# A change to a kernel

A Trainium2 kernel in raw Bass. Each change is traced through the code before it is run; then its result is given, and at the end why.

## The inputs

The reference program's inputs, by name, type and shape:

~~~text
dense_ctx: float32 [512, 16]
ids: int32 [512, 27]
tbl_0: float32 [1250, 128]
tbl_1: float32 [1000, 128]
tbl_2: float32 [12500, 128]
tbl_3: float32 [1250, 128]
tbl_4: float32 [125000, 128]
tbl_5: float32 [1000, 128]
tbl_6: float32 [12500, 128]
tbl_7: float32 [1000, 128]
tbl_8: float32 [1000, 128]
tbl_9: float32 [1250, 128]
tbl_10: float32 [1000, 128]
tbl_11: float32 [12500, 128]
tbl_12: float32 [12500, 128]
tbl_13: float32 [12500, 128]
tbl_14: float32 [12500, 128]
tbl_15: float32 [1250, 128]
tbl_16: float32 [1000, 128]
tbl_17: float32 [1000, 128]
tbl_18: float32 [1250, 128]
tbl_19: float32 [12500, 128]
tbl_20: float32 [12500, 128]
tbl_21: float32 [1250, 128]
tbl_22: float32 [1250, 128]
tbl_23: float32 [1250, 128]
tbl_24: float32 [1250, 128]
tbl_25: float32 [1000, 128]
tbl_26: float32 [1250, 128]
W_top1: float32 [367, 512]
b_top1: float32 [512]
W_top2: float32 [512, 256]
b_top2: float32 [256]
W_top3: float32 [256, 1]
~~~

## The kernel

This version passes the check below. Lines that stand in the diff are not repeated here, as marked.

~~~python
from contextlib import ExitStack
import concourse.bass as bass
import concourse.mybir as mybir
import numpy as np
FP32 = mybir.dt.float32
FP32R = mybir.dt.float32r
INT32 = mybir.dt.int32
ALU = mybir.AluOpType
ACT = mybir.ActivationFunctionType
P = 128
BATCH = 512
DIM = 128
ROWS = [1250, 1000, 12500, 1250, 125000, 1000, 12500, 1000, 1000, 1250, 1000, 12500, 12500, 12500,
        12500, 1250, 1000, 1000, 1250, 12500, 12500, 1250, 1250, 1250, 1250, 1000, 1250]
NF = len(ROWS)
DENSE = 16
# ... lines 17 to 23 stand in the diff
CHUNKS = [ROWS[f] // CHUNK for f in SELECTED]
MAX_CHUNKS = max(CHUNKS)
FIRST_CHUNK = [sum(CHUNKS[:k]) for k in range(NS + 1)]
FIRST_ONEHOT = [FIRST_CHUNK[k] - k for k in range(NS + 1)]
CHUNK_OF = [FIRST_CHUNK[k] + c for k in range(NS) for c in range(CHUNKS[k] - 1)]
SIZES = sorted(set(CHUNKS))
PER_BANK = 4
LOOKUP_GROUPS = [list(range(g, min(g + PER_BANK, NL))) for g in range(0, NL, PER_BANK)]
# ... lines 32 to 77 stand in the diff
    def add(*steps):
        for step in steps:
            if step[0] == "gram" and step[2] == 0:
                while lookups and lookups[0][1] <= step[1]:
                    order.append(lookups.pop(0))
            order.append(step)
    def add_lookups():
        order.append(lookups.pop(0))
    for k in range(NS):
        add(("select", k))
# ... lines 88 to 102 stand in the diff
def tower(nc, dense, ids, ids_rows, tables, w1, b1, w2, b2, w3, out):
# ... lines 104 to 139 stand in the diff
        ids_in = sem("ids_in")
        gathered = [[sem(f"gathered_{t}_{g}") for g in range(NG)] for t in range(TILES)]
        table_in = [sem(f"table_in_{r}") for r in range(RAW_RING)]
        ids_all_in = [sem(f"ids_all_in_{r}") for r in range(IDS_RING)]
        w_in = sem("w_in")
        dense_in = [sem(f"dense_in_{t}") for t in range(2)]
# ... lines 146 to 151 stand in the diff
        negated = sem("negated")
        onehot_done = sem("onehot_done")
        distance_done = sem("distance_done")
        last_done = sem("last_done")
        chunk_used = sem("chunk_used")
        transposed = sem("transposed")
        lookups_read = sem("lookups_read")
        selected_read = sem("selected_read")
# ... lines 160 to 165 stand in the diff
        featsT_done = sem("featsT_done")
        l1_full = sem("l1_full")
        h1_done = sem("h1_done")
        l2_full = sem("l2_full")
        h2_done = sem("h2_done")
# ... lines 171 to 181 stand in the diff
            def load_selected(k):
                f, n = SELECTED[k], CHUNKS[k]
                if k >= IDS_RING:
                    sp.wait_ge(onehot_done, FIRST_ONEHOT[k - IDS_RING + 1])
                    sp.wait_ge(distance_done, k - IDS_RING + 1)
                sp.dma_start(ids_all[:, k % IDS_RING, :],
                             ids_rows[f:f + 1, :].broadcast_to([CHUNK, BATCH])).then_inc(ids_all_in[k % IDS_RING], 16)
                if k < BY_SCALAR:
                    return
                if k >= RAW_RING:
                    sp.wait_ge(hi_done, k - RAW_RING + 1)
# ... lines 193 to 204 stand in the diff
                if t >= 2:
                    sp.wait_ge(featsT_full, t - 1)
                sp.dma_start(feats[:, t % 2, NPAIRS:FEATURES], dense[t * P:(t + 1) * P, :]).then_inc(dense_in[t % 2], 16)
            load_dense(0)
# ... lines 209 to 214 stand in the diff
            sp.dma_start(out.rearrange("n o -> o n"), y_sb[:, :]).then_inc(out_done, 16)
            sp.wait_ge(out_done, 16)
        @block.gpsimd
        def _(pool):
            for n, chunks in enumerate(SIZES):
# ... lines 220 to 239 stand in the diff
                n, r = CHUNKS[k], k % TABLE_RING
# ... lines 241 to 256 stand in the diff
            for k in range(BY_SCALAR):
                f, n = SELECTED[k], CHUNKS[k]
                act.dma_start(raw[:, k, 0:n * DIM], tables[f].rearrange("(p c) d -> p (c d)", c=n)).then_inc(table_in[k], 16)
# ... lines 260 to 274 stand in the diff
            for n, chunks in enumerate(SIZES):
                act.activation(minus_last[:, n:n + 1], number[:, n, chunks - 1:chunks], ACT.Copy,
                               scale=-1.0).then_inc(negated, 1)
            act.wait_ge(negated, len(SIZES))
            select_last(0)
            for step in SCHEDULE:
                if step[0] == "select":
                    if step[1] + 1 < NS:
                        select_last(step[1] + 1)
                    read_selected(step[1])
                    if step[1] + 2 < NS:
                        split_hi(step[1] + 2)
                elif step[0] == "transpose":
                    read_lookups(step[1], step[2])
                elif step[0] == "gram":
# ... lines 290 to 298 stand in the diff
                    act.wait_ge(w_in, 16 * 5)
                    if t:
                        act.wait_ge(l2_full, K3 * t)
                    for m in range(K2):
                        if m % 2 == 0:
                            act.wait_ge(l1_full, 2 * t + m // 2 + 1)
                        act.activation(h1T[:, m * P:(m + 1) * P], mlp[:, m // 2, (m % 2) * P:(m % 2 + 1) * P],
                                       ACT.Relu, bias=b1_sb[:, m:m + 1]).then_inc(h1_done, 1)
                elif step[0] == "layer2":
                    t = step[1]
                    if t:
                        act.wait_ge(l3_full, t)
                    for m in range(K3):
                        act.wait_ge(l2_full, K3 * t + m + 1)
                        act.activation(h2T[:, m * P:(m + 1) * P], mlp[:, m, 0:P], ACT.Relu,
                                       bias=b2_sb[:, m:m + 1]).then_inc(h2_done, 1)
        @block.vector
        def _(dve):
            dve.wait_ge(setup, SETUP)
            for n, chunks in enumerate(SIZES):
# ... lines 319 to 327 stand in the diff
                for c in range(CHUNKS[k] - 1):
                    n = FIRST_ONEHOT[k] + c
                    if n >= ONEHOT_RING:
                        dve.wait_ge(chunk_used, CHUNK_OF[n - ONEHOT_RING] + 1)
# ... lines 332 to 339 stand in the diff
                    if step[1] == 0:
# ... lines 341 to 374 stand in the diff
                    dve.wait_ge(featsT_full, t + 1)
                    if t:
                        dve.wait_ge(l1_full, 2 * t)
                    dve.tensor_copy(featsT[:, :], mlp[:, 0, 0:K1 * P]).then_inc(featsT_done, 1)
                elif step[0] == "layer3":
                    t = step[1]
                    dve.wait_ge(l3_full, t + 1)
                    dve.tensor_copy(y_sb[:, t * P:(t + 1) * P], mlp[0:1, 0, 0:P]).then_inc(y_done, 1)
        @block.tensor
        def _(pe):
            pe.wait_ge(setup, SETUP)
            def keep_busy(times):
                for _ in range(times):
                    pe.matmul(mlp[:, 1, 0:P], identity[:, :], identity[:, :], start=True, stop=True)
            keep_busy(WARM_UP)
            for step in SCHEDULE:
                kind, t = step[0], step[1]
                if kind == "select":
# ... lines 393 to 402 stand in the diff
                            return onehot_last[:, k % 2, :]
# ... lines 404 to 448 stand in the diff
                        pe.wait_ge(y_done, t)
# ... lines 450 to 456 stand in the diff
                        keep_busy(KEEP_BUSY)
                elif kind == "layer1":
                    pe.wait_ge(w_in, 16 * 5)
                    pe.wait_ge(featsT_done, t + 1)
                    for m in range(K2):
                        for k in range(K1):
                            last = pe.matmul(mlp[:, m // 2, (m % 2) * P:(m % 2 + 1) * P], w1_sb[:, k, m * P:(m + 1) * P],
                                             featsT[:, k * P:(k + 1) * P], start=(k == 0), stop=(k == K1 - 1))
                        if m % 2:
                            last.then_inc(l1_full, 1)
                elif kind == "layer2":
                    for m in range(K3):
                        for k in range(K2):
                            pe.wait_ge(h1_done, K2 * t + max(k + 1, 2))
                            last = pe.matmul(mlp[:, m, 0:P], w2_sb[:, k, m * P:(m + 1) * P],
                                             h1T[:, k * P:(k + 1) * P], start=(k == 0), stop=(k == K2 - 1))
                        last.then_inc(l2_full, 1)
                elif kind == "layer3":
                    for k in range(K3):
                        pe.wait_ge(h2_done, K3 * t + k + 1)
                        last = pe.matmul(mlp[0:1, 0, 0:P], w3_sb[:, k:k + 1], h2T[:, k * P:(k + 1) * P],
                                         start=(k == 0), stop=(k == K3 - 1))
                    last.then_inc(l3_full, 1)
def kernel(**inputs):
    import concourse.bacc as bacc
    from concourse.bass_utils import run_bass_kernel_spmd
    def columns(v):
        return np.ascontiguousarray(np.asarray(v).reshape(-1, P).T)
    w1 = np.asarray(inputs["W_top1"])
    w1_rows = np.zeros((K1 * P, H1), w1.dtype)
    w1_rows[:FEATURES] = w1[feature_rows()]
    ids = np.ascontiguousarray(inputs["ids"])
    arrays = {
        "in_dense": np.ascontiguousarray(inputs["dense_ctx"]),
        "in_ids": np.ascontiguousarray(ids.reshape(TILES, P, NF).transpose(1, 0, 2)),
        "in_ids_rows": np.ascontiguousarray(ids.T),
        **{f"in_tbl_{f}": np.ascontiguousarray(inputs[f"tbl_{f}"]) for f in range(NF)},
        "in_w1": w1_rows,
        "in_b1": columns(inputs["b_top1"]),
        "in_w2": np.ascontiguousarray(inputs["W_top2"]),
        "in_b2": columns(inputs["b_top2"]),
        "in_w3": columns(inputs["W_top3"]),
    }
    nc = bacc.Bacc("TRN2", target_bir_lowering=False, num_devices=1)
    dram = {name: nc.dram_tensor(name, a.shape, mybir.dt.from_np(a.dtype), kind="ExternalInput").ap()
            for name, a in arrays.items()}
    y = nc.dram_tensor("out_y", (BATCH, 1), FP32, kind="ExternalOutput").ap()
    tower(nc, dram["in_dense"], dram["in_ids"], dram["in_ids_rows"], [dram[f"in_tbl_{f}"] for f in range(NF)],
          dram["in_w1"], dram["in_b1"], dram["in_w2"], dram["in_b2"], dram["in_w3"], y)
    return run_bass_kernel_spmd(nc, [arrays], core_ids=[0]).results[0]["out_y"]
~~~

## The check

Each version is built for the chip and then run in the instruction-level simulator with its race detector on. The run must end, and the outputs must be finite and agree with the reference within bounds. A version can fail by a data race, a semaphore race, a deadlock, NaN or inf, wrong values, a read of memory that it has not written, or a refusal by the build. The simulator fills memory that was never written with NaN and refuses most reads of bytes that still belong to an earlier tile.

## Change 1, to the kernel above

~~~diff
--- before.py
+++ after.py
@@ -17,7 +17,7 @@
 H1, H2 = 512, 256
 TILES = BATCH // P
 CHUNK = 125
-SELECTED = sorted(sorted(range(NF), key=lambda f: (ROWS[f], f))[:9], key=lambda f: (ROWS[f], f))
+SELECTED = sorted(sorted(range(NF), key=lambda f: (ROWS[f], f))[:10], key=lambda f: (ROWS[f], f))
 LOOKED_UP = [f for f in range(NF) if f not in SELECTED]
 SLOTS = LOOKED_UP + SELECTED
 NS, NL = len(SELECTED), len(LOOKED_UP)
@@ -32,46 +32,67 @@
 NG = len(LOOKUP_GROUPS)
 QUAD = 32
 SIDE = P // QUAD
-USED = (SIDE - 1) * QUAD + NF
 GROUPS = P // SIDE
-STEP_GROUPS = 8
+STEP_GROUPS = 4
 STEPS = GROUPS // STEP_GROUPS
+HALF_STEPS = STEPS // 2
 WIDTH = 4
 def pack_plan():
-    copies, pairs = [], []
+    steps, pairs = [], []
     blocks = range(1, NF, WIDTH)
     for b0 in blocks:
         rows = min(WIDTH, NF - b0)
-        copies.append((b0 * QUAD, QUAD, rows, b0))
+        steps.append(("rectangle", b0, rows, b0))
         pairs += [(a, b) for b in range(b0, b0 + rows) for a in range(b0)]
     for r in range(1, WIDTH):
         inner = [b0 for b0 in blocks if b0 + r < NF]
-        copies.append(((1 + r) * QUAD + 1, WIDTH * (QUAD + 1), len(inner), r))
+        steps.append(("triangles", r, len(inner), r))
         pairs += [(b0 + x, b0 + r) for b0 in inner for x in range(r)]
-    return copies, pairs
-COPIES, PAIRS = pack_plan()
+    return steps, pairs
+def pair_views(square, kind, at, count, width):
+    if kind == "rectangle":
+        ba = square[:, at * QUAD:(at + count) * QUAD].rearrange("p (r x) -> p r x", x=QUAD)
+        ab = square[:, 0:width * QUAD].rearrange("p (x r) -> p r x", r=QUAD)
+        return ba[:, :, 0:width], ab[:, at:at + count, :]
+    diagonal = WIDTH * (QUAD + 1)
+    first = (1 + at) * QUAD + 1
+    ba = square[:, first:first + diagonal * count].rearrange("p (i y) -> p i y", y=diagonal)
+    first = QUAD + 1 + at
+    ab = square[:, first:first + diagonal * count].rearrange("p (i y) -> p i y", y=diagonal)
+    ab = ab[:, :, 0:WIDTH * QUAD].rearrange("p i (x y) -> p i x y", y=QUAD)
+    return ba[:, :, 0:width], ab[:, :, 0:width, 0]
+PACKING, PAIRS = pack_plan()
 NPAIRS = NF * (NF - 1) // 2
 FEATURES = NPAIRS + DENSE
 K1 = -(-FEATURES // P)
 K2, K3 = H1 // P, H2 // P
-WRITTEN = [sum(count * width for _, _, count, width in COPIES[:n]) for n in range(len(COPIES) + 1)]
-COPIES_OF = [min(n for n, w in enumerate(WRITTEN) if w >= min((k + 1) * P, NPAIRS)) for k in range(K1)]
-ROOM = max(first + step * count for first, step, count, _ in COPIES)
+WRITTEN = [sum(count * width for *_, count, width in PACKING[:n]) for n in range(len(PACKING) + 1)]
+PACKED_BY = [min(n for n, w in enumerate(WRITTEN) if w >= min((k + 1) * P, NPAIRS)) for k in range(K1)]
+ROOM = WIDTH * (QUAD + 1) * -(-NF // WIDTH) + 2 * QUAD + 1
 WARM_UP = 10
 KEEP_BUSY = 4
 LATE = 1
-SPREAD = [1, 1, 1, 2]
-ONEHOT_RING = 10
+SPREAD = {0: [1] * 5 + [0] * 3, 1: [1] * 5 + [0] * 3, 2: [1] * 5 + [0] * 3, 3: [0] * 8}
+MLP_AT = {1: {4: ["features"], 5: ["layer1"], 6: ["layer2"], 7: ["layer3"]},
+          2: {4: ["features"], 5: ["layer1"], 6: ["layer2"], 7: ["layer3"]},
+          3: {-1: ["features", "layer1", "layer2", "layer3"]}}
+ACT_QUADS = [2] * 8
+ONEHOT_RING = 7
 RAW_RING = 3
 TABLE_RING = 2
 BY_SCALAR = 2
 IDS_RING = 3
+ROWS_RING = 7
 def feature_rows():
     at = []
     for a, b in PAIRS:
         i, j = sorted((SLOTS[a], SLOTS[b]))
         at.append(j * (j - 1) // 2 + i)
     return at + list(range(NPAIRS, FEATURES))
+def act_blocks(n):
+    return n // STEPS * sum(ACT_QUADS) + sum(ACT_QUADS[:n % STEPS])
+def dve_blocks(n):
+    return SIDE * n - act_blocks(n)
 def schedule():
     lookups = [("transpose", t, g) for t in range(TILES) for g in range(NG)]
     order = []
@@ -88,15 +109,14 @@
         if k >= LATE:
             add_lookups()
     for t in range(TILES):
+        during = MLP_AT.get(t, {})
+        add(*[(stage, t - 1) for stage in during.get(-1, [])])
         for c in range(STEPS):
             add(("gram", t, c))
-            for _ in range(SPREAD[c]):
+            for _ in range(SPREAD[t][c]):
                 if lookups and lookups[0][1] <= t + 1:
                     add_lookups()
-            if t == TILES - 1:
-                add(*[[("features", t - 1)], [("layer1", t - 1)], [], [("layer2", t - 1), ("layer3", t - 1)]][c])
-            elif t:
-                add(("features layer1 layer2 layer3".split()[c], t - 1))
+            add(*[(stage, t - 1) for stage in during.get(c, [])])
     add(*[(stage, TILES - 1) for stage in ("features", "layer1", "layer2", "layer3")])
     return order
 SCHEDULE = schedule()
@@ -104,36 +124,41 @@
     with ExitStack() as ctx:
         def sb(name, shape, dt=FP32):
             return ctx.enter_context(nc.sbuf_tensor(name, shape, dt))
+        selecting = ExitStack()
+        def sel(name, shape, dt=FP32):
+            return selecting.enter_context(nc.sbuf_tensor(name, shape, dt))
         def ps(name, shape):
             return ctx.enter_context(nc.psum_tensor(name, shape, FP32))
         def sem(name):
             return ctx.enter_context(nc.semaphore(name))
         ids_sb = sb("ids_sb", [P, TILES, NF], INT32)
-        rows_sb = sb("rows_sb", [P, TILES, NL, DIM])
-        ids_all = sb("ids_all", [CHUNK, IDS_RING, BATCH], INT32)
-        raw = sb("raw", [CHUNK, RAW_RING, MAX_CHUNKS * DIM])
-        hi = sb("hi", [CHUNK, TABLE_RING, MAX_CHUNKS * DIM], FP32R)
-        lo = sb("lo", [CHUNK, TABLE_RING, MAX_CHUNKS * DIM], FP32R)
-        onehot = sb("onehot", [CHUNK, ONEHOT_RING, BATCH], FP32R)
-        onehot_last = sb("onehot_last", [CHUNK, 2, BATCH], FP32R)
-        distance = sb("distance", [CHUNK, BATCH])
-        number_i = sb("number_i", [CHUNK, 2, MAX_CHUNKS], INT32)
-        number = sb("number", [CHUNK, 2, MAX_CHUNKS])
-        minus_last = sb("minus_last", [CHUNK, 2])
-        embT = sb("embT", [P, TILES, GROUPS, SIDE, QUAD])
+        rows_sb = sb("rows_sb", [P, ROWS_RING, PER_BANK, DIM])
+        embT = sb("embT", [P, TILES, GROUPS, 2, SIDE, QUAD], FP32R)
         identity = sb("identity", [P, P])
-        blocks = sb("blocks", [P, GROUPS, NF])
+        zero = sb("zero", [P, 1])
+        feats = sb("feats", [P, 2, K1 * P])
+        y_sb = sb("y_sb", [1, BATCH])
+        w3_sb = sb("w3_sb", [P, K3])
+        b1_sb = sb("b1_sb", [P, K2])
+        b2_sb = sb("b2_sb", [P, K3])
+        ids_all = sel("ids_all", [CHUNK, IDS_RING, BATCH], INT32)
+        raw = sel("raw", [CHUNK, RAW_RING, MAX_CHUNKS * DIM])
+        hi = sel("hi", [CHUNK, TABLE_RING, MAX_CHUNKS * DIM], FP32R)
+        lo = sel("lo", [CHUNK, TABLE_RING, MAX_CHUNKS * DIM], FP32R)
+        onehot = sel("onehot", [CHUNK, ONEHOT_RING, BATCH], FP32R)
+        onehot_last = sel("onehot_last", [CHUNK, 2, BATCH], FP32R)
+        number_i = sel("number_i", [CHUNK, 2, MAX_CHUNKS], INT32)
+        number = sel("number", [CHUNK, 2, MAX_CHUNKS])
+        minus_last = sel("minus_last", [CHUNK, 2])
+        selecting.close()
+        w1_sb = sb("w1_sb", [P, K1, H1])
+        w2_sb = sb("w2_sb", [P, K2, H2])
+        blocks = sb("blocks", [P, GROUPS, 2, NF])
+        sums = sb("sums", [P, GROUPS, NF])
         square = sb("square", [P, ROOM])
-        feats = sb("feats", [P, 2, K1 * P])
         featsT = sb("featsT", [P, K1 * P])
         h1T = sb("h1T", [P, K2 * P])
         h2T = sb("h2T", [P, K3 * P])
-        y_sb = sb("y_sb", [1, BATCH])
-        w1_sb = sb("w1_sb", [P, K1, H1])
-        w2_sb = sb("w2_sb", [P, K2, H2])
-        w3_sb = sb("w3_sb", [P, K3])
-        b1_sb = sb("b1_sb", [P, K2])
-        b2_sb = sb("b2_sb", [P, K3])
         rowsT = ps("rowsT", [P, 2, BATCH])
         gram = ps("gram", [P, 2, 2, BATCH])
         mlp = ps("mlp", [P, 2, BATCH])
@@ -146,6 +171,7 @@
         out_done = sem("out_done")
         setup = sem("setup")
         number_done = sem("number_done")
+        low_padded = sem("low_padded")
         pad_done = sem("pad_done")
         hi_done = sem("hi_done")
         lo_done = sem("lo_done")
@@ -160,6 +186,8 @@
         gram_full = sem("gram_full")
         blocks_act = sem("blocks_act")
         blocks_dve = sem("blocks_dve")
+        lookups_low = sem("lookups_low")
+        summed = sem("summed")
         square_done = sem("square_done")
         packed = sem("packed")
         featsT_full = sem("featsT_full")
@@ -171,11 +199,10 @@
         l3_full = sem("l3_full")
         y_done = sem("y_done")
         def block_in(n, q):
-            rows = gram[q * QUAD:min((q + 1) * QUAD, USED), n % 2, :, 0:4 * SIDE * NF]
-            return rows.rearrange("p b (g m) -> p b g m", g=4)[:, :, :, q * NF:(q + 1) * NF]
+            rows = gram[q * QUAD:(q + 1) * QUAD, n % 2, :, :].rearrange("p b (g m x) -> p (b g) m x", m=2, x=P)
+            return rows[:, :, :, q * QUAD:q * QUAD + NF]
         def block_out(c, q):
-            rows = blocks[q * QUAD:min((q + 1) * QUAD, USED), c * STEP_GROUPS:(c + 1) * STEP_GROUPS, :]
-            return rows.rearrange("p (b g) f -> p b g f", b=2)
+            return blocks[q * QUAD:(q + 1) * QUAD, c * STEP_GROUPS:(c + 1) * STEP_GROUPS, :, :]
         block = ctx.enter_context(nc.Block())
         @block.sync
         def _(sp):
@@ -193,12 +220,10 @@
                     sp.wait_ge(lo_done, k - RAW_RING + 1)
                 sp.dma_start(raw[:, k % RAW_RING, 0:n * DIM],
                              tables[f].rearrange("(p c) d -> p (c d)", c=n)).then_inc(table_in[k % RAW_RING], 16)
+            sp.dma_start(ids_sb[:, :, :], ids).then_inc(ids_in, 16)
             load_selected(0)
-            sp.dma_start(ids_sb[:, :, :], ids).then_inc(ids_in, 16)
             load_selected(1)
             load_selected(2)
-            sp.dma_start(w1_sb[:, :, :], w1.rearrange("(k p) n -> p k n", p=P)).then_inc(w_in, 16)
-            sp.dma_start(w2_sb[:, :, :], w2.rearrange("(k p) n -> p k n", p=P)).then_inc(w_in, 16)
             for dst, src in ((w3_sb, w3), (b1_sb, b1), (b2_sb, b2)):
                 sp.dma_start(dst[:, :], src).then_inc(w_in, 16)
             def load_dense(t):
@@ -209,6 +234,9 @@
             load_dense(1)
             for k in range(3, NS):
                 load_selected(k)
+            sp.wait_ge(chunk_used, FIRST_CHUNK[NS])
+            sp.dma_start(w1_sb[:, :, :], w1.rearrange("(k p) n -> p k n", p=P)).then_inc(w_in, 16)
+            sp.dma_start(w2_sb[:, :, :], w2.rearrange("(k p) n -> p k n", p=P)).then_inc(w_in, 16)
             load_dense(2)
             load_dense(3)
             sp.wait_ge(y_done, TILES)
@@ -220,20 +248,26 @@
                 pool.iota(number_i[:, n, 0:chunks], pattern=[[1, chunks]], base=0,
                           channel_multiplier=chunks).then_inc(setup, 1)
             pool.memset(identity[:, :], 0.0).then_inc(setup, 1)
-            constants = len(SIZES) + 1
+            pool.memset(zero[:, :], 0.0).then_inc(setup, 1)
+            constants = len(SIZES) + 2
             pool.wait_ge(setup, constants)
             pool.affine_select(out=identity[:, :], in_=identity[:, :], compare_op=ALU.not_equal, fill=1.0,
                                base=0, pattern=[[-1, P]], channel_multiplier=1).then_inc(setup, 1)
             pool.wait_ge(ids_in, 16)
             for t in range(TILES):
                 for g, group in enumerate(LOOKUP_GROUPS):
-                    for n in group:
-                        f = LOOKED_UP[n]
+                    n = t * NG + g
+                    if n >= ROWS_RING:
+                        pool.wait_ge(transposed, n - ROWS_RING + 1)
+                    for x, slot in enumerate(group):
+                        f = LOOKED_UP[slot]
                         pool.indirect_dma_start(
-                            rows_sb[:, t, n, :], None, tables[f],
+                            rows_sb[:, n % ROWS_RING, x, :], None, tables[f],
                             bass.IndirectOffsetOnAxis(ap=ids_sb[:, t, f:f + 1], axis=0),
                         ).then_inc(gathered[t][g], 16)
-        SETUP = len(SIZES) + 2
+        SETUP = len(SIZES) + 3
+        def halves(width):
+            return (0, width // 2), (width // 2, width)
         @block.scalar
         def _(act):
             def split_hi(k):
@@ -241,16 +275,18 @@
                 act.wait_ge(table_in[k % RAW_RING], 16 * (k // RAW_RING + 1))
                 if k >= TABLE_RING:
                     act.wait_ge(chunk_used, FIRST_CHUNK[k - TABLE_RING + 1])
-                act.activation(hi[:, r, 0:n * DIM], raw[:, k % RAW_RING, 0:n * DIM], ACT.Copy).then_inc(hi_done, 1)
+                for first, last in halves(n * DIM):
+                    act.activation(hi[:, r, first:last], raw[:, k % RAW_RING, first:last], ACT.Copy).then_inc(hi_done, 1)
             def read_selected(k):
                 act.wait_ge(chunk_used, FIRST_CHUNK[k + 1])
-                act.activation(embT[:, :, :, :, NL + k].rearrange("p t g s -> p t s g"),
-                               mlp[:, k % 2, :].rearrange("p (t s g) -> p t s g", t=TILES, s=SIDE),
-                               ACT.Copy).then_inc(selected_read, 1)
+                for part in range(2):
+                    act.activation(embT[:, :, :, part, :, NL + k].rearrange("p t g s -> p t s g"),
+                                   gram[:, k % 2, part, :].rearrange("p (t s g) -> p t s g", t=TILES, s=SIDE),
+                                   ACT.Copy).then_inc(selected_read, 1)
             def read_lookups(t, g):
                 group = LOOKUP_GROUPS[g]
                 act.wait_ge(transposed, t * NG + g + 1)
-                act.activation(embT[:, t, :, :, group[0]:group[-1] + 1].rearrange("p g s f -> p f s g"),
+                act.activation(embT[:, t, :, 0, :, group[0]:group[-1] + 1].rearrange("p g s f -> p f s g"),
                                rowsT[:, (t * NG + g) % 2, 0:len(group) * P].rearrange(
                                    "p (f s g) -> p f s g", s=SIDE, g=GROUPS),
                                ACT.Copy).then_inc(lookups_read, 1)
@@ -260,15 +296,18 @@
             def select_last(k):
                 act.wait_ge(ids_all_in[k % IDS_RING], 16 * (k // IDS_RING + 1))
                 size = SIZES.index(CHUNKS[k])
-                if k:
-                    act.wait_ge(last_done, k)
-                act.activation(distance[:, :], ids_all[:, k % IDS_RING, :], ACT.Abs,
+                if k >= 2:
+                    act.wait_ge(chunk_used, FIRST_CHUNK[k - 1])
+                act.activation(onehot_last[:, k % 2, :], ids_all[:, k % IDS_RING, :], ACT.Abs,
                                bias=minus_last[:, size:size + 1]).then_inc(distance_done, 1)
                 act.wait_ge(distance_done, k + 1)
-                if k >= 2:
-                    act.wait_ge(chunk_used, FIRST_CHUNK[k - 1])
-                act.activation(onehot_last[:, k % 2, :], distance[:, :], ACT.Relu,
+                act.activation(onehot_last[:, k % 2, :], onehot_last[:, k % 2, :], ACT.Relu,
                                bias=1.0, scale=-1.0).then_inc(last_done, 1)
+            act.wait_ge(setup, SETUP)
+            for t in range(TILES):
+                pads = embT[:, t, :, 1, :, NF:QUAD]
+                act.activation(pads, zero[:, 0:1].unsqueeze(2).unsqueeze(3).broadcast_to([P, GROUPS, SIDE, QUAD - NF]),
+                               ACT.Copy).then_inc(low_padded, 1)
             split_hi(0)
             split_hi(1)
             act.wait_ge(number_done, len(SIZES))
@@ -290,9 +329,9 @@
                     _, t, c = step
                     n = t * STEPS + c
                     act.wait_ge(gram_full, n + 1)
-                    if t and c == 0:
-                        act.wait_ge(square_done, t)
-                    for q in range(SIDE // 2):
+                    if t and c % HALF_STEPS == 0:
+                        act.wait_ge(summed, 2 * (t - 1) + c // HALF_STEPS + 1)
+                    for q in range(ACT_QUADS[c]):
                         act.activation(block_out(c, q), block_in(n, q), ACT.Copy).then_inc(blocks_act, 1)
                 elif step[0] == "layer1":
                     t = step[1]
@@ -319,9 +358,10 @@
                 dve.tensor_copy(number[:, n, 0:chunks], number_i[:, n, 0:chunks]).then_inc(number_done, 1)
             def split_lo(k):
                 n, r = CHUNKS[k], k % TABLE_RING
-                dve.wait_ge(hi_done, k + 1)
-                dve.tensor_tensor(lo[:, r, 0:n * DIM], raw[:, k % RAW_RING, 0:n * DIM],
-                                  hi[:, r, 0:n * DIM], ALU.subtract).then_inc(lo_done, 1)
+                for h, (first, last) in enumerate(halves(n * DIM)):
+                    dve.wait_ge(hi_done, 2 * k + h + 1)
+                    dve.tensor_tensor(lo[:, r, first:last], raw[:, k % RAW_RING, first:last],
+                                      hi[:, r, first:last], ALU.subtract).then_inc(lo_done, 1)
             def select(k):
                 size = SIZES.index(CHUNKS[k])
                 dve.wait_ge(ids_all_in[k % IDS_RING], 16 * (k // IDS_RING + 1))
@@ -332,8 +372,9 @@
                     dve.tensor_scalar(onehot[:, n % ONEHOT_RING, :], ids_all[:, k % IDS_RING, :],
                                       number[:, size, c:c + 1], None, ALU.is_equal).then_inc(onehot_done, 1)
             dve.wait_ge(number_done, len(SIZES))
-            zeros = [blocks[P - QUAD:P, :, :], feats[:, :, FEATURES:K1 * P]]
-            zeros += [embT[:, t, :, :, NF:QUAD].rearrange("p g s f -> p (g s) f") for t in range(TILES)]
+            for t in range(TILES):
+                dve.memset(embT[:, t, :, 0, :, NF:QUAD].bitcast(FP32), 0.0).then_inc(pad_done, 1)
+            dve.memset(feats[:, :, FEATURES:K1 * P], 0.0).then_inc(pad_done, 1)
             for step in SCHEDULE:
                 if step[0] == "select":
                     select(step[1])
@@ -341,34 +382,49 @@
                         split_lo(0)
                     if step[1] + 1 < NS:
                         split_lo(step[1] + 1)
-                    if step[1] >= NS - len(zeros):
-                        dve.memset(zeros[step[1] - NS], 0.0).then_inc(pad_done, 1)
+                elif step[0] == "transpose":
+                    _, t, g = step
+                    n = t * NG + g
+                    slots = slice(LOOKUP_GROUPS[g][0], LOOKUP_GROUPS[g][-1] + 1)
+                    dve.wait_ge(lookups_read, n + 1)
+                    dve.tensor_tensor(embT[:, t, :, 1, :, slots].rearrange("p g s f -> p f s g"),
+                                      rowsT[:, n % 2, 0:len(LOOKUP_GROUPS[g]) * P].rearrange(
+                                          "p (f s g) -> p f s g", s=SIDE, g=GROUPS),
+                                      embT[:, t, :, 0, :, slots].rearrange("p g s f -> p f s g"),
+                                      ALU.subtract).then_inc(lookups_low, 1)
                 elif step[0] == "gram":
                     _, t, c = step
                     n = t * STEPS + c
-                    if n == 0:
-                        dve.wait_ge(pad_done, 2 + TILES)
                     dve.wait_ge(gram_full, n + 1)
-                    if t and c == 0:
+                    if t and c % HALF_STEPS == 0:
+                        dve.wait_ge(summed, 2 * (t - 1) + c // HALF_STEPS + 1)
+                    for q in range(ACT_QUADS[c], SIDE):
+                        dve.tensor_copy(block_out(c, q), block_in(n, q)).then_inc(blocks_dve, 1)
+                    if (c + 1) % HALF_STEPS:
+                        continue
+                    dve.wait_ge(blocks_act, act_blocks(n + 1))
+                    dve.wait_ge(blocks_dve, dve_blocks(n + 1))
+                    if t:
                         dve.wait_ge(square_done, t)
-                    for q in range(SIDE // 2, SIDE):
-                        dve.tensor_copy(block_out(c, q), block_in(n, q)).then_inc(blocks_dve, 1)
+                    half = slice((c + 1 - HALF_STEPS) * STEP_GROUPS, (c + 1) * STEP_GROUPS)
+                    dve.scalar_tensor_tensor(sums[:, half, :], blocks[:, half, 0, :], 0.5, blocks[:, half, 1, :],
+                                             ALU.mult, ALU.add).then_inc(summed, 1)
                     if c < STEPS - 1:
                         continue
-                    dve.wait_ge(blocks_act, 2 * STEPS * (t + 1))
-                    dve.wait_ge(blocks_dve, 2 * STEPS * (t + 1))
+                    dve.wait_ge(summed, 2 * (t + 1))
                     if t:
-                        dve.wait_ge(packed, len(COPIES) * t)
+                        dve.wait_ge(packed, len(PACKING) * t)
                     dve.transpose(square[:, 0:NF * QUAD].rearrange("p (j i) -> p j i", i=QUAD),
-                                  blocks[:, :, :].rearrange("p g j -> p j g")).then_inc(square_done, 1)
+                                  sums[:, :, :].rearrange("p g j -> p j g")).then_inc(square_done, 1)
                     dve.wait_ge(square_done, t + 1)
                     if t >= 2:
                         dve.wait_ge(featsT_full, t - 1)
                     at = 0
-                    for first, pitch, count, width in COPIES:
-                        src = square[:, first:first + pitch * count].rearrange("p (r x) -> p r x", x=pitch)
+                    for packing in PACKING:
+                        count, width = packing[2:]
                         dst = feats[:, t % 2, at:at + count * width].rearrange("p (r x) -> p r x", x=width)
-                        dve.tensor_copy(dst, src[:, :, 0:width]).then_inc(packed, 1)
+                        ba, ab = pair_views(square, *packing)
+                        dve.tensor_tensor(dst, ba, ab, ALU.add).then_inc(packed, 1)
                         at += count * width
                 elif step[0] == "features":
                     t = step[1]
@@ -393,10 +449,8 @@
                     k = t
                     r = k % TABLE_RING
                     n = CHUNKS[k]
-                    bank = mlp[:, k % 2, :]
                     if k >= 2:
-                        pe.wait_ge(selected_read, k - 1)
-                    pe.wait_ge(hi_done, k + 1)
+                        pe.wait_ge(selected_read, 2 * (k - 1))
                     def moving(c):
                         if c == n - 1:
                             pe.wait_ge(last_done, k + 1)
@@ -404,45 +458,46 @@
                         q = FIRST_ONEHOT[k] + c
                         pe.wait_ge(onehot_done, q + 1)
                         return onehot[:, q % ONEHOT_RING, :]
+                    def product(part, c, ones):
+                        pe.wait_ge((hi_done, lo_done)[part], 2 * k + 1 + c // (n // 2))
+                        return pe.matmul(gram[:, k % 2, part, :], (hi, lo)[part][:, r, c * DIM:(c + 1) * DIM],
+                                         ones, start=(c == 0), stop=(c == n - 1))
                     if k == 0:
                         for c in range(n):
-                            pe.matmul(bank, hi[:, r, c * DIM:(c + 1) * DIM], moving(c), start=(c == 0), stop=False)
-                        pe.wait_ge(lo_done, 1)
+                            product(0, c, moving(c))
                         for c in range(n):
-                            pe.matmul(bank, lo[:, r, c * DIM:(c + 1) * DIM], moving(c), start=False,
-                                      stop=(c == n - 1)).then_inc(chunk_used, 1)
+                            product(1, c, moving(c)).then_inc(chunk_used, 1)
                         continue
-                    pe.wait_ge(lo_done, k + 1)
                     for c in range(n):
                         ones = moving(c)
-                        pe.matmul(bank, hi[:, r, c * DIM:(c + 1) * DIM], ones, start=(c == 0), stop=False)
-                        pe.matmul(bank, lo[:, r, c * DIM:(c + 1) * DIM], ones, start=False,
-                                  stop=(c == n - 1)).then_inc(chunk_used, 1)
+                        product(0, c, ones)
+                        product(1, c, ones).then_inc(chunk_used, 1)
                 elif kind == "transpose":
                     g = step[2]
                     pe.wait_ge(gathered[t][g], 16 * len(LOOKUP_GROUPS[g]))
                     n = t * NG + g
                     if n >= 2:
                         pe.wait_ge(lookups_read, n - 1)
-                    for x, m in enumerate(LOOKUP_GROUPS[g]):
-                        last = pe.transpose(rowsT[:, n % 2, x * P:(x + 1) * P], rows_sb[:, t, m, :], identity[:, :])
+                        pe.wait_ge(lookups_low, n - 1)
+                    for x in range(len(LOOKUP_GROUPS[g])):
+                        last = pe.transpose(rowsT[:, n % 2, x * P:(x + 1) * P], rows_sb[:, n % ROWS_RING, x, :], identity[:, :])
                     last.then_inc(transposed, 1)
                 elif kind == "gram":
                     c = step[2]
                     n = t * STEPS + c
                     if c == 0:
-                        pe.wait_ge(pad_done, 2 + TILES)
-                        pe.wait_ge(selected_read, NS)
+                        pe.wait_ge(pad_done, TILES + 1)
+                        pe.wait_ge(low_padded, TILES)
+                        pe.wait_ge(selected_read, 2 * NS)
                         pe.wait_ge(lookups_read, NG * (t + 1))
+                        pe.wait_ge(lookups_low, NG * (t + 1))
                     if n >= 2:
-                        pe.wait_ge(blocks_act, 2 * (n - 1))
-                        pe.wait_ge(blocks_dve, 2 * (n - 1))
+                        pe.wait_ge(blocks_act, act_blocks(n - 1))
+                        pe.wait_ge(blocks_dve, dve_blocks(n - 1))
                     for g in range(STEP_GROUPS):
-                        first = c * STEP_GROUPS + g
-                        padded = embT[:, t, first, :, :].rearrange("p s f -> p (s f)")[:, 0:USED]
-                        four = embT[:, t, first, :, 0:NF]
-                        last = pe.matmul(gram[0:USED, n % 2, g // 4, (g % 4) * SIDE * NF:(g % 4 + 1) * SIDE * NF],
-                                         padded, four, start=True, stop=True)
+                        both = embT[:, t, c * STEP_GROUPS + g].rearrange("p m s f -> p (m s f)")
+                        last = pe.matmul(gram[:, n % 2, g // 2, (g % 2) * 2 * P:(g % 2 + 1) * 2 * P],
+                                         both[:, 0:P], both, start=True, stop=True)
                     last.then_inc(gram_full, 1)
                 elif kind == "features":
                     if t:
@@ -450,7 +505,7 @@
                     for k in range(K1):
                         if k == K1 - 1:
                             pe.wait_ge(dense_in[t % 2], 16 * (t // 2 + 1))
-                        pe.wait_ge(packed, len(COPIES) * t + COPIES_OF[k])
+                        pe.wait_ge(packed, len(PACKING) * t + PACKED_BY[k])
                         last = pe.transpose(mlp[:, 0, k * P:(k + 1) * P], feats[:, t % 2, k * P:(k + 1) * P], identity[:, :])
                     last.then_inc(featsT_full, 1)
                     if t == TILES - 1:
~~~

### Trace

**1. The diff, hunk by hunk.**
- SELECTED takes 10 tables, so NS=10, NL=17, and LOOKUP_GROUPS has sizes 4,4,4,4,1 with NG=5. CHUNKS is eight 8s and two 10s; FIRST_CHUNK[10]=84.
- STEP_GROUPS is 4, STEPS 8, HALF_STEPS 4. New `pair_views`, PACKING, PACKED_BY, ROOM, SPREAD, MLP_AT and ACT_QUADS; ONEHOT_RING becomes 7 and ROWS_RING is 7.
- `schedule` places the MLP stages by MLP_AT.
- SBUF: embT gains a high/low axis in FP32R. The selection buffers sit in `selecting`, closed before w1_sb, w2_sb, blocks, sums, square, featsT, h1T and h2T.
- New semaphores are low_padded, lookups_low and summed. `block_in` and `block_out` are reshaped.
- sync: ids load first; w1 and w2 load after chunk_used 84.
- gpsimd: `zero`, and rows_sb as a ring of 7.
- scalar: `split_hi` in halves, `read_selected` in two parts, the last one-hot in place, low pads.
- vector: `split_lo` in halves, low lookups, sums, packing by addition.
- tensor: selection accumulates in gram, with half-table waits; gram matmuls are 256 wide.

**2. Space.** Lasting bytes per partition: 432+14336+131072+512+4+3072+2048+8+16+8=151508. Selection bytes: 6144+15360+10240+10240+14336+4096+80+80+8=60584. The sum is 212092. The Trainium skill gives about 208 KiB usable, about 212,800 bytes, so about 700 bytes remain; rounding the few small tensors up to 32 bytes still fits. The second set is 6144+4096+6912+3456+3956+1536+2048+1024=29172 and lies inside the 60584. PSUM: rowsT 2, gram 4, mlp 2 banks, eight in all.

**3. Reused bytes.** Can w1 or blocks land on live selection data? The w1 DMA follows `sp.wait_ge(chunk_used, FIRST_CHUNK[NS])`, i.e. 84, after the last selection matmul, which itself waited for every one-hot, hi and lo. blocks is written after gram_full, whose matmul followed `pe.wait_ge(selected_read, 2 * NS)`. Both orderings hold.

**4. Halved table counts.** `split_hi(k)` now increments hi_done twice per table, and `split_lo(k)` increments lo_done twice. Which waits count them?
- `split_lo` waits `2 * k + h + 1`: table 0 gives 1 and 2, table 9 gives 19 and 20. Correct.
- `product` waits `2 * k + 1 + c // (n // 2)`: with n=8, c=0..3 gives 2k+1 and c=4..7 gives 2k+2. Correct; n=10 splits at 5.
- `load_selected` still has `sp.wait_ge(hi_done, k - RAW_RING + 1)` and, as an unchanged diff context line, `sp.wait_ge(lo_done, k - RAW_RING + 1)`. These count whole tables.

For k=3 both ask for 1. Table 3 goes to raw slot 3%3=0, `raw[:, 0, 0:1024]`. Table 0 in that slot has been split only in `[0:512]` when lo_done reaches 1. The second DVE subtract, which reads `raw[:, 0, 512:1024]`, brings lo_done to 2, and nothing waits for that.

**5. Does another wait on the sync queue cover k=3?** The ids waits come first: `sp.wait_ge(onehot_done, FIRST_ONEHOT[1])` is 7, and DVE issues those seven one-hots in `select(0)` before `split_lo(0)`. `distance_done` ≥ 1 comes from `select_last(0)`, an ACT instruction; ACT issues it after `split_hi(0)` and `split_hi(1)`, so it says nothing of the DVE subtract. `load_dense(0)` and `load_dense(1)` take no wait, since `if t >= 2` guards theirs. lo_done ≥ 1 is the only DVE progress after the one-hots. So the table-3 DMA into the upper half of slot 0 is unordered against the second half of `split_lo(0)`.

For k=4 the counts ask for 2 where 4 are needed, but onehot_done ≥ 14 comes from `select(1)`, issued behind `split_lo(1)` on DVE. The same queue relation may help k=5 and later; k=3 has no such later DVE instruction.

**6. Selection on PE and ACT.** Banks gram[k%2] are rewritten after `selected_read` ≥ 2(k-1), i.e. both parts of table k-2. The in-place one-hot waits chunk_used FIRST_CHUNK[k-1] before the Abs and distance_done before the Relu. DVE ring 7: n=7 waits for chunk_used CHUNK_OF[0]+1=1, which PE gives once `split_lo(0)` ran; the seven one-hots of table 0 are issued before that, so no cycle shows.

**7. Lookups.** Nine are added in the selects, one at t=0, five each at t=1 and t=2: 20. Gather n=7 waits transposed ≥ 1, n=19 waits 13. PE reuses rowsT after both lookups_read and lookups_low reach n-1. The DVE subtract has one PSUM input and follows `lookups_read` n+1, so ACT has left that bank.

**8. Pads.** pad_done is 4+1=5, matching TILES+1; low_padded is 4. SETUP=5 equals two iotas, two memsets and the select. The zero broadcast is [P,32,4,5], as is `pads`. Columns 27..31 of both parts are therefore written before gram.

**9. Gram and packing.** A bank holds 2×256 fp32, exactly 512. ACT and DVE each take two quadrants: `act_blocks(8)`=16 and `dve_blocks(8)`=16. With 0.5·hh+h·l, adding ij and ji gives hh plus both cross terms. Packing r=1 has 7 triangles: 65+924=989=ROOM; read cells stay below 864, which the transpose wrote. blocks is rewritten after summed 2(t-1)+1 or +2, and sums after square_done t.

**10. Weighing.** Space, shapes, pads and reused bytes close on quoted lines. The unscaled wait in `load_selected` leaves the table-3 load unordered with DVE's read of the upper half of raw slot 0, whatever the timing of one run. A race detector should report this early, before any output is compared; stale or mixed values would be the secondary effect. The forecast is a data race on raw.

Verdict before the run: it fails with a data race (chance of passing: 4 in 100).

### Result

The version failed with a data race.

~~~text
RaceCondition: Single-core race (core 0)
WRITE(raw) without proper synchronization with prior op READ(raw) which is DVE instruction #16, but this WRITE is only synchronized with DVE instructions through #15. The current op is SDMA packets on HWDGE queue of SP (qSPDynamicHW) engines 0,1,2,3,4 (#11 on engine 0).
Prior Instruction I-685 : DVE TensorTensor wait:S[hi_done]>=2 out=[dt.float32r@lo_set+512:[[2560, 125], [1, 512]]] in=[dt.float32@raw_set+512:[[3840, 125], [1, 512]], dt.float32r@hi_set+512:[[2560, 125], [1, 512]]] op=AluOpType.subtract  update:S[lo_done]++1
Current Instruction I-67 :  SP DMACopy wait:S[lo_done]>=1 out=[dt.float32@raw_set:[[3840, 125], [1, 1024]]] in=[dt.float32@in_tbl_8_set:[[1024, 125], [1, 1024]]] queue=qSPDynamicHW mode=Copy oob_is_err=True cce_op=AluOpType.bypass single_packet=False ant_dge_precooked=True  update:S[table_in_0]+=16
~~~

## Trying a fix

Step 4 found this fault. `DMACopy wait:S[lo_done]>=1` is the table-3 load; DVE #16 is the second half of `split_lo(0)`, which raises lo_done to 2. Both raw waits must count two increments per table, so the hi_done line is scaled too.

~~~diff
--- before.py
+++ after.py
@@ -217,6 +217,6 @@
                     return
                 if k >= RAW_RING:
-                    sp.wait_ge(hi_done, k - RAW_RING + 1)
-                    sp.wait_ge(lo_done, k - RAW_RING + 1)
+                    sp.wait_ge(hi_done, 2 * (k - RAW_RING + 1))
+                    sp.wait_ge(lo_done, 2 * (k - RAW_RING + 1))
                 sp.dma_start(raw[:, k % RAW_RING, 0:n * DIM],
                              tables[f].rearrange("(p c) d -> p (c d)", c=n)).then_inc(table_in[k % RAW_RING], 16)
~~~

Table 3 now waits for hi_done 2 and lo_done 2, table 9 for 14 and 14, so both readers of a raw slot have ended. `split_lo(k - 3)` is issued in step k - 4 and needs no table k, so no cycle arises. Space is unchanged. The remaining risk is a race or wrong value in the reused selection bytes or the new gram path, which the early stop hid; their printed waits appear to close. Chance of passing: 85 in 100.

The patched version passed the check.

The pass bears out the `lo_done` line, in the simulator only, since the patched version was not run on a chip. It cures the fault and gives up only the unsafe overlap. The `hi_done` line went untested alone, and "Both raw waits must count" overstates it: each half of DVE's subtract waits for that half of `hi`, so the scaled `lo_done` wait covers it. "issued in step k - 4" fails for k=3, where `split_lo(0)` comes in step 0.

## Why change 1 failed

The rule, from the message, is that a write must be synchronized with the earlier read of the same bytes. In the passing kernel the unscaled lines held because one increment covered the whole table's subtract.

A chip is exposed too (not run): the Trainium skill's architecture page calls unsynced concurrent access to the same memory a real hazard. The subtract could mix two tables into `lo`.

The trace in hindsight. The forecast was right, and by the true cause. Step 4 decided it, and step 5 showed that no earlier SP wait covers k=3.

One phrase in step 4 is false: "nothing waits for that". PE's `product` waits for `lo_done` 2 at k=0 from c=4, and the k=4 load waits for 2; it is the k=3 load that does not.

The recounted sums hold: 212092 bytes, 84 chunks, 20 lookups, ROOM 989. The pass of the patched version agrees with steps 2, 3 and 6 to 9, in the simulator only. The trace named no second fault, and the run showed none.

To carry over. When one instruction is split into several that each increment a semaphore, recount every wait on that semaphore, including waits on other engines in lines the change leaves alone, such as the one that frees a ring slot. Each must count all the parts whose work it needs, unless another wait already covers them.
